# A change to a kernel

A Trainium2 kernel in Tile for eight cores. Each change is traced through the code before it is run; then its result is given, and at the end why.

## The inputs

From the reference program:

~~~python
kernel_name = 'mk_conv_attn_hybrid_d2_conv_nchw128_f0c822'
~~~

The reference program's inputs, by name, type and shape, before any split over the cores:

~~~text
x: bfloat16 [8, 128, 48, 48]
L0_conv_Wq: bfloat16 [128, 128]
L0_conv_bq: bfloat16 [128]
L0_conv_Wk: bfloat16 [128, 128]
L0_conv_bk: bfloat16 [128]
L0_conv_Wv: bfloat16 [128, 128]
L0_conv_bv: bfloat16 [128]
L0_conv_se_w1: bfloat16 [8, 128]
L0_conv_se_w2: bfloat16 [128, 8]
L0_conv_gamma: bfloat16 [1]
L1_ffn_router_w: bfloat16 [128, 8]
L1_ffn_router_b: bfloat16 [8]
L1_ffn_expert_w: bfloat16 [8, 128, 128]
L1_ffn_expert_b: bfloat16 [8, 128]
~~~

## The kernel

This version passes the check below.

~~~python
import heapq
from contextlib import ExitStack
from concourse import mybir, bass, masks
F32 = mybir.dt.float32
BF = mybir.dt.bfloat16
U32 = mybir.dt.uint32
ALU = mybir.AluOpType
ACT = mybir.ActivationFunctionType
N = 2304
C = 128
NB = N // 128
E = 8
L1_CHUNKS = [3] * 6
L2_CHUNKS = [3, 3, 3, 3, 3, 2, 1]
MAXB = 3
LOOKAHEAD = 2
def input_shard_spec():
    return {"x": (("core_a", "core_b", "hbm"), None, None, None)}
def spans(sizes):
    res, s = [], 0
    for n in sizes:
        res.append((s, n))
        s += n
    return res
def kernel(tc, ins, outs):
    nc = tc.nc
    out = outs[0]
    with ExitStack() as st:
        const = st.enter_context(tc.sbuf_pool(name="const", bufs=1))
        small = st.enter_context(tc.sbuf_pool(name="small", bufs=4))
        work = st.enter_context(tc.sbuf_pool(name="work", bufs=3))
        ppool = st.enter_context(tc.sbuf_pool(name="pp", bufs=8))
        ps_s = st.enter_context(tc.psum_pool(name="ps_s", bufs=3))
        ps_av = st.enter_context(tc.psum_pool(name="ps_av", bufs=2))
        ps_m = st.enter_context(tc.psum_pool(name="ps_m", bufs=3))
        def misc(shape, dt=F32):
            return ps_m.tile(shape, dt, name="misc", tag="misc")
        def load(name, shape, src, eng=None, dt=BF):
            tl = const.tile(shape, dt, name=name)
            (eng or nc.sync).dma_start(out=tl[:], in_=src)
            return tl
        x_sb = const.tile([C, N], BF, name="x_sb")
        xv = ins["x"].rearrange("b c h w -> (b c) (h w)")
        for k in range(6):
            nc.sync.dma_start(out=x_sb[:, k * 384:(k + 1) * 384], in_=xv[:, k * 384:(k + 1) * 384])
        warm = const.tile([C, 1], F32, name="warm")
        nc.vector.memset(warm[:], 0.0)
        nc.scalar.activation(warm[:], warm[:], ACT.Exp)
        blank = const.tile([C, 512], BF, name="blank")
        nc.vector.memset(blank[:], 0.0)
        def keep_warm(n, cols):
            wp = misc([C, 512])
            for _ in range(n):
                nc.tensor.matmul(wp[:, 0:cols], lhsT=blank[:, 0:128], rhs=blank[:, 0:cols], start=True, stop=True)
        wq = load("wq", [C, C], ins["L0_conv_Wq"][:, :])
        wk = load("wk", [C, C], ins["L0_conv_Wk"][:, :])
        bq = load("bq", [C, 1], ins["L0_conv_bq"][:].unsqueeze(1))
        wv = load("wv", [C, C], ins["L0_conv_Wv"][:, :])
        gam = load("gam", [C, 1], ins["L0_conv_gamma"][:].unsqueeze(0).to_broadcast([C, 1]))
        bv = load("bv", [C, 1], ins["L0_conv_bv"][:].unsqueeze(1))
        w1 = load("w1", [8, C], ins["L0_conv_se_w1"][:, :])
        w2 = load("w2", [C, 8], ins["L0_conv_se_w2"][:, :])
        rw = load("rw", [C, E], ins["L1_ffn_router_w"][:, :])
        rb = load("rb", [C, E], ins["L1_ffn_router_b"][:].unsqueeze(0).to_broadcast([C, E]))
        we = load("we", [C, E, C], ins["L1_ffn_expert_w"][:, :, :].rearrange("e d c -> d e c"))
        eb = load("eb", [E, C], ins["L1_ffn_expert_b"][:, :])
        gmat = const.tile([C, C], F32, name="gmat")
        nc.gpsimd.memset(gmat[:], 1.0 / 6.0)
        g3 = gmat[:].rearrange("p (q r) -> p q r", r=4)
        nc.gpsimd.affine_select(out=g3, in_=g3, pattern=[[-4, 32], [0, 4]], compare_op=ALU.is_ge, fill=0.0,
                                base=0, channel_multiplier=1)
        nc.gpsimd.affine_select(out=g3, in_=g3, pattern=[[4, 32], [0, 4]], compare_op=ALU.is_ge, fill=0.0,
                                base=3, channel_multiplier=-1)
        gmat2 = const.tile([C, C], F32, name="gmat2")
        nc.gpsimd.tensor_scalar(gmat2[:], gmat[:], 1.0 / 1536.0, None, op0=ALU.mult)
        epsc = const.tile([C, 3], F32, name="epsc")
        nc.gpsimd.memset(epsc[:], 0.0)
        nc.gpsimd.memset(epsc[:, 1:2], 1.5e-5)
        mhalf = const.tile([C, MAXB], F32, name="mhalf")
        nc.gpsimd.memset(mhalf[:], -0.5)
        ident = const.tile([C, C], BF, name="ident")
        masks.make_identity(nc, ident[:])
        identf = const.tile([C, C], F32, name="identf")
        nc.gpsimd.tensor_copy(identf[:], ident[:])
        iota8 = const.tile([C, E], U32, name="iota8")
        nc.gpsimd.iota(iota8[:], pattern=[[1, E]], base=0, channel_multiplier=0)
        v = const.tile([C, NB, 130], BF, name="v")
        nc.gpsimd.memset(v[:, :, 128:129], 1.0)
        s = const.tile([C, NB, 130], BF, name="s")
        nc.gpsimd.memset(s[:, :, 128:129], 1.0)
        stats = const.tile([C, 4, 6], F32, name="stats")
        for q, k in enumerate((0, 1, 4, 5)):
            nc.vector.bn_stats(stats[:, q, :], x_sb[:, k * 384:(k + 1) * 384])
        asum = const.tile([C, 2, 3], F32, name="asum")
        scrap = const.tile([C, 4, 384], BF, name="scrap")
        for q, k in enumerate((2, 3)):
            xs = x_sb[:, k * 384:(k + 1) * 384]
            nc.scalar.activation(scrap[:, 2 * q, :], xs, ACT.Identity, accum_out=asum[:, q, 0:1])
            nc.scalar.activation(scrap[:, 2 * q + 1, :], xs, ACT.Square, accum_out=asum[:, q, 1:2])
            nc.vector.tensor_scalar_mul(asum[:, q, 2:3], asum[:, q, 0:1], -1.0)
        mv = const.tile([C, 3], F32, name="mv")
        nc.vector.bn_aggr(mv[:, 0:2], stats[:].rearrange("p a b -> p (a b)"))
        nc.vector.scalar_tensor_tensor(mv[:, 1:2], mv[:, 0:1], mv[:, 0:1], mv[:, 1:2], op0=ALU.mult, op1=ALU.add)
        nc.vector.tensor_scalar_mul(mv[:, 2:3], mv[:, 0:1], -1.0)
        gps = misc([C, 3])
        def group_stats():
            nc.tensor.matmul(gps[:], lhsT=gmat[:], rhs=epsc[:], start=True, stop=False)
            for q in range(2):
                nc.tensor.matmul(gps[:], lhsT=gmat2[:], rhs=asum[:, q, :], start=False, stop=False)
            nc.tensor.matmul(gps[:], lhsT=gmat[:], rhs=mv[:], start=False, stop=True)
        aps = misc([C, C])
        at = const.tile([C, C], BF, name="at")
        ab = const.tile([C, 1], F32, name="ab")
        wvt = const.tile([C, C], BF, name="wvt")
        gst = const.tile([C, 3], F32, name="gst")
        ve = const.tile([C, 1], F32, name="ve")
        rstd = const.tile([C, 1], F32, name="rstd")
        xn = const.tile([C, N], BF, name="xn")
        def xn_chunk(k):
            sl = slice(k * 384, (k + 1) * 384)
            nc.vector.tensor_scalar(xn[:, sl], x_sb[:, sl], gst[:, 0:1], rstd[:, 0:1],
                                    op0=ALU.subtract, op1=ALU.mult)
        def fold_weights():
            nc.tensor.matmul(aps[:], lhsT=wq[:], rhs=wk[:], start=True, stop=True)
            nc.scalar.copy(at[:], aps[:])
            abps = misc([C, 1])
            nc.tensor.matmul(abps[:], lhsT=wk[:], rhs=bq[:], start=True, stop=True)
            nc.scalar.copy(ab[:], abps[:])
        def fold_values():
            wvps = misc([C, C], BF)
            nc.tensor.transpose(wvps[:], wv[:], ident[:])
            nc.vector.tensor_scalar_mul(wvt[:], wvps[:], gam[:, 0:1])
        g = const.tile([C, N], BF, name="g")
        def g_chunk(k):
            sl = slice(k * 384, (k + 1) * 384)
            gp = misc([C, 384])
            nc.tensor.matmul(gp[:], lhsT=at[:], rhs=xn[:, sl], start=True, stop=True)
            if k == 0:
                nc.scalar.activation(g[:, sl], gp[:], ACT.Identity, bias=ab[:, 0:1])
            else:
                nc.vector.tensor_scalar_add(g[:, sl], gp[:], ab[:, 0:1])
        def v_chunk(k):
            vp = misc([C, 3, C])
            for b in range(3):
                j = k * 3 + b
                nc.tensor.matmul(vp[:, b, :], lhsT=xn[:, j * 128:(j + 1) * 128], rhs=wvt[:], start=True, stop=True)
            nc.vector.tensor_copy(v[:, k * 3:(k + 1) * 3, 0:128], vp[:])
        xr = const.tile([C, N], F32, name="xr")
        xrt = const.tile([C, NB, C], F32, name="xrt")
        w1t = const.tile([C, 8], F32, name="w1t")
        w2t = const.tile([8, C], F32, name="w2t")
        ym = const.tile([C, 1], F32, name="ym")
        h1 = const.tile([8, 1], F32, name="h1")
        yr = const.tile([C, 1], F32, name="yr")
        alpha = const.tile([C, 1], F32, name="alpha")
        beta = const.tile([C, 1], F32, name="beta")
        def se_weights():
            w1ps = misc([C, 8], BF)
            nc.tensor.transpose(w1ps[:], w1[:], ident[0:8, 0:8])
            nc.vector.tensor_copy(w1t[:], w1ps[:])
            w2ps = misc([8, C], BF)
            nc.tensor.transpose(w2ps[:], w2[:], ident[:])
            nc.vector.tensor_copy(w2t[:], w2ps[:])
            nc.vector.tensor_add(ym[:], asum[:, 0, 0:1], asum[:, 1, 0:1])
            nc.vector.tensor_scalar(ym[:], ym[:], 1.0 / 2304.0, gst[:, 0:1], op0=ALU.mult, op1=ALU.subtract)
            nc.vector.scalar_tensor_tensor(ym[:], mv[:, 0:1], 2.0 / 3.0, ym[:], op0=ALU.mult, op1=ALU.add)
            nc.vector.tensor_mul(ym[:], ym[:], rstd[:])
        def se_hidden():
            h1p = misc([8, 1])
            nc.tensor.matmul(h1p[:], lhsT=w1t[:], rhs=ym[:], start=True, stop=True)
            nc.vector.tensor_scalar_max(h1[:], h1p[:], 0.0)
        def se_gate():
            h2p = misc([C, 1])
            nc.tensor.matmul(h2p[:], lhsT=w2t[:], rhs=h1[:], start=True, stop=True)
            ysig = const.tile([C, 1], F32, name="ysig")
            nc.scalar.activation(ysig[:], h2p[:], ACT.Tanh, scale=0.5)
            nc.vector.tensor_scalar(ysig[:], ysig[:], 0.5, 0.5, op0=ALU.mult, op1=ALU.add)
            nc.vector.tensor_mul(yr[:], ysig[:], rstd[:])
            nc.vector.tensor_scalar_add(alpha[:], yr[:], 1.0)
            gbv = const.tile([C, 1], F32, name="gbv")
            nc.vector.tensor_mul(gbv[:], gam[:], bv[:])
            nc.vector.scalar_tensor_tensor(beta[:], yr[:], gst[:, 2:3], gbv[:], op0=ALU.mult, op1=ALU.add)
            for k in range(6):
                sl = slice(k * 384, (k + 1) * 384)
                nc.gpsimd.tensor_scalar(xr[:, sl], x_sb[:, sl], alpha[:, 0:1], beta[:, 0:1],
                                        op0=ALU.mult, op1=ALU.add)
        def xr_chunk(k):
            xp = misc([C, 3, C])
            for b in range(3):
                j = k * 3 + b
                nc.tensor.transpose(xp[:, b, :], xr[:, j * 128:(j + 1) * 128], identf[:])
            nc.vector.tensor_copy(xrt[:, k * 3:(k + 1) * 3, :], xp[:])
        def norm_rows(src, b0, nb):
            mvb = small.tile([C, MAXB, 2], F32, name="mvb", tag="mvb")
            for b in range(nb):
                s6 = small.tile([C, 6], F32, name="s6", tag="s6")
                nc.vector.bn_stats(s6[:], src[:, b0 + b, :])
                nc.vector.bn_aggr(mvb[:, b, :], s6[:])
            ve_ = small.tile([C, MAXB], F32, name="ve_", tag="ve_")
            nc.vector.tensor_scalar_add(ve_[:, 0:nb], mvb[:, 0:nb, 1], 1e-5)
            rs = small.tile([C, MAXB], F32, name="rs", tag="rs")
            nc.gpsimd.tensor_tensor(rs[:, 0:nb], ve_[:, 0:nb], mhalf[:, 0:nb], op=ALU.pow)
            return mvb, rs
        t = const.tile([C, NB, C], F32, name="t")
        sT = const.tile([C, N], BF, name="sT")
        t2 = const.tile([C, NB, C], F32, name="t2")
        every = const.tile([C, 8, N], BF, name="every")
        rlall = const.tile([C, NB], F32, name="rlall")
        varall = const.tile([C, NB], F32, name="varall")
        ones = const.tile([C, 1], BF, name="ones")
        nc.gpsimd.memset(ones[:], 1.0)
        seen = const.tile([1, 8], F32, name="seen")
        mine = const.tile([1, 1], F32, name="mine")
        def pick_experts(hT, gates, nb):
            lp = misc([C, MAXB, E])
            for b in range(nb):
                nc.tensor.matmul(lp[:, b, :], lhsT=hT[:, b * 128:(b + 1) * 128], rhs=rw[:], start=True, stop=True)
            lg = small.tile([C, MAXB, E], F32, name="lg", tag="lg")
            nc.vector.tensor_add(lg[:, 0:nb], lp[:, 0:nb], rb[:].unsqueeze(1).to_broadcast([C, nb, E]))
            top = small.tile([C, MAXB, 8], F32, name="top", tag="top")
            idx = small.tile([C, MAXB, 8], U32, name="idx", tag="idx")
            for b in range(nb):
                nc.vector.max(top[:, b, :], lg[:, b, :])
            dd = small.tile([C, MAXB], F32, name="dd", tag="dd")
            nc.vector.tensor_sub(dd[:, 0:nb], top[:, 0:nb, 0], top[:, 0:nb, 1])
            th = small.tile([C, MAXB], F32, name="th", tag="th")
            nc.scalar.activation(th[:, 0:nb], dd[:, 0:nb], ACT.Tanh, scale=0.5)
            for b in range(nb):
                nc.vector.max_index(idx[:, b, :], top[:, b, :], lg[:, b, :])
            eq = small.tile([C, 2, MAXB, E], F32, name="eq", tag="eq")
            for r in range(2):
                nc.vector.tensor_tensor(eq[:, r, 0:nb], iota8[:].unsqueeze(1).to_broadcast([C, nb, E]),
                                        idx[:, 0:nb, r:r + 1].to_broadcast([C, nb, E]), op=ALU.is_equal)
            g2 = small.tile([C, 2, MAXB], F32, name="g2", tag="g2")
            nc.vector.tensor_scalar(g2[:, 0, 0:nb], th[:, 0:nb], 0.5, 0.5, op0=ALU.mult, op1=ALU.add)
            nc.vector.tensor_scalar(g2[:, 1, 0:nb], th[:, 0:nb], -0.5, 0.5, op0=ALU.mult, op1=ALU.add)
            nc.vector.tensor_mul(eq[:, :, 0:nb], eq[:, :, 0:nb],
                                 g2[:, :, 0:nb].unsqueeze(3).to_broadcast([C, 2, nb, E]))
            nc.vector.tensor_add(gates[:, 0:nb], eq[:, 0, 0:nb], eq[:, 1, 0:nb])
        def gather_to_out(cc, recv, part, sl):
            inc = cc.remote_dma_broadcast_einops(every[:, :, sl], part, remote_sem=recv, repeat="R p f -> S p R f")
            cc.wait_inc(recv, inc, acquire=[every[:, :, sl]])
            nc.sync.dma_start(out=out.rearrange("r c h w -> c r (h w)")[:, :, sl], in_=every[:, :, sl])
        def guard_count():
            ok = const.tile([C, NB], F32, name="ok")
            okb = const.tile([C, NB], BF, name="okb")
            nc.vector.tensor_scalar(ok[:], rlall[:], 1e-25, None, op0=ALU.is_ge)
            nc.vector.scalar_tensor_tensor(ok[:], rlall[:], 1e25, ok[:], op0=ALU.is_le, op1=ALU.mult)
            nc.vector.scalar_tensor_tensor(okb[:], varall[:], 2e-5, ok[:], op0=ALU.is_ge, op1=ALU.mult)
            fl = misc([1, NB])
            nc.tensor.matmul(fl[:], lhsT=ones[:], rhs=okb[:], start=True, stop=True)
            nc.vector.reduce_sum(mine[:], fl[:], axis=mybir.AxisListType.X)
        def guard_share():
            recv = cc.sems[len(L2_CHUNKS)]
            inc = cc.remote_dma_broadcast_einops(seen[:].unsqueeze(2), mine[:], remote_sem=recv,
                                                 repeat="R p f -> S p R f")
            cc.wait_inc(recv, inc, acquire=[seen[:]])
        def guard_flag():
            tot = const.tile([1, 1], F32, name="tot")
            nc.vector.reduce_sum(tot[:], seen[:], axis=mybir.AxisListType.X)
            bad = const.tile([1, 1], mybir.dt.int32, name="bad")
            nc.vector.tensor_scalar(bad[:], tot[:], 8.0 * N - 0.5, None, op0=ALU.is_lt)
            state["bad"] = bad
        def recompute():
            def attend(ib, queries, keys, vals):
                row, prow = xr, x_sb
                for k in range(6):
                    sp = ps_s.tile([C, 384], F32, name="sp", tag="sp")
                    nc.tensor.matmul(sp[:], lhsT=queries[:, bass.ds(ib * 128, 128)], rhs=keys[:, k * 384:(k + 1) * 384],
                                     start=True, stop=True)
                    nc.vector.tensor_copy(row[:, k * 384:(k + 1) * 384], sp[:])
                neg = small.tile([C, 1], F32, name="neg", tag="neg")
                nc.vector.reduce_max(neg[:], row[:], axis=mybir.AxisListType.X)
                nc.vector.tensor_scalar_mul(neg[:], neg[:], -1.0)
                nc.scalar.activation(prow[:], row[:], ACT.Exp, bias=neg[:, 0:1])
                av = ps_av.tile([C, MAXB, 129], F32, name="av", tag="av")
                for k in range(6):
                    tp = misc([C, 384], BF)
                    for b in range(3):
                        j = k * 3 + b
                        nc.tensor.transpose(tp[:, b * 128:(b + 1) * 128], prow[:, j * 128:(j + 1) * 128], ident[:])
                    pt = ppool.tile([C, 384], BF, name="p", tag="p")
                    nc.vector.tensor_copy(pt[:], tp[:])
                    for b in range(3):
                        j = k * 3 + b
                        nc.tensor.matmul(av[:, 0, :], lhsT=pt[:, b * 128:(b + 1) * 128], rhs=vals[:, j, 0:129],
                                         start=(j == 0), stop=(j == NB - 1))
                rl = small.tile([C, MAXB], F32, name="rl", tag="rl")
                nc.vector.reciprocal(rl[:, 0:1], av[:, 0, 128:129])
                return av, rl
            def normed_transpose(src, dst, dst_t):
                mvb, rs = norm_rows(src, 0, 1)
                nc.vector.tensor_scalar(dst, src[:, 0, :], mvb[:, 0, 0:1], rs[:, 0:1], op0=ALU.subtract, op1=ALU.mult)
                tp = misc([C, 384], BF)
                nc.tensor.transpose(tp[:, 0:128], dst, ident[:])
                nc.vector.tensor_copy(dst_t, tp[:, 0:128])
            tb = const.tile([C, 1, C], F32, name="tb")
            sb = const.tile([C, C], BF, name="sb")
            with tc.For_i(0, NB) as ib:
                av, rl = attend(ib, g, xn, v)
                nc.vector.scalar_tensor_tensor(tb[:, 0, :], av[:, 0, 0:128], rl[:, 0:1],
                                               xrt[:, bass.ds(ib, 1), :].rearrange("p a c -> p (a c)"),
                                               op0=ALU.mult, op1=ALU.add)
                nc.vector.tensor_copy(t[:, bass.ds(ib, 1), :], tb[:])
                normed_transpose(tb, sb[:], sT[:, bass.ds(ib * 128, 128)])
                nc.vector.tensor_copy(s[:, bass.ds(ib, 1), 0:128], sb[:].unsqueeze(1))
            with tc.For_i(0, NB) as ib:
                av, rl = attend(ib, sT, sT, s)
                nc.vector.scalar_tensor_tensor(tb[:, 0, :], av[:, 0, 0:128], rl[:, 0:1],
                                               t[:, bass.ds(ib, 1), :].rearrange("p a c -> p (a c)"),
                                               op0=ALU.mult, op1=ALU.add)
                hT = work.tile([C, 384], BF, name="hT", tag="hT")
                normed_transpose(tb, sb[:], hT[:, 0:128])
                gates = small.tile([C, MAXB, E], BF, name="gates", tag="gates")
                pick_experts(hT, gates, 1)
                gtp = misc([E, 384], BF)
                nc.tensor.transpose(gtp[:, 0:128], gates[:, 0, :], ident[:])
                gT = work.tile([E, 384], BF, name="gT", tag="gT")
                nc.scalar.copy(gT[:, 0:128], gtp[:, 0:128])
                yw = work.tile([C, E, C], BF, name="yw", tag="yw")
                zb = work.tile([C, MAXB, C], BF, name="z", tag="z")
                nc.vector.tensor_copy(zb[:, 0, :], tb[:, 0, :])
                for q in range(2):
                    yp = misc([C, 4, C])
                    nc.tensor.matmul(yp[:].rearrange("p e c -> p (e c)"), lhsT=hT[:, 0:128],
                                     rhs=we[:, q * 4:(q + 1) * 4, :].rearrange("p e c -> p (e c)"),
                                     start=True, stop=True)
                    nc.vector.tensor_tensor(yw[:, q * 4:(q + 1) * 4, :], yp[:],
                                            gates[:, 0, q * 4:(q + 1) * 4].unsqueeze(2).to_broadcast([C, 4, C]),
                                            op=ALU.mult)
                op = misc([C, MAXB, C])
                nc.tensor.matmul(op[:, 0, :], lhsT=eb[:], rhs=gT[:, 0:128], start=True, stop=False)
                nc.tensor.matmul(op[:, 0, :], lhsT=zb[:, 0, :], rhs=ident[:], start=False, stop=False)
                for e in range(E):
                    nc.tensor.matmul(op[:, 0, :], lhsT=yw[:, e, :], rhs=ident[:], start=False, stop=(e == E - 1))
                nc.scalar.copy(g[:, bass.ds(ib * 128, 128)], op[:, 0, :])
            with tc.collective(replica_groups=[list(range(8))], shared_outs=[every[:]], sems=1) as cc2:
                gather_to_out(cc2, cc2.sems[0], g[:], slice(0, N))
        def post1(k, b0, nb, av):
            rl = rlall[:, b0:b0 + nb]
            nc.vector.reciprocal(rl, av[:, 0:nb, 128])
            for b in range(nb):
                nc.vector.scalar_tensor_tensor(t[:, b0 + b, :], av[:, b, 0:128], rl[:, b:b + 1], xrt[:, b0 + b, :],
                                               op0=ALU.mult, op1=ALU.add)
            mvb, rs = norm_rows(t, b0, nb)
            nc.gpsimd.tensor_copy(varall[:, b0:b0 + nb], mvb[:, 0:nb, 1])
            for b in range(nb):
                nc.vector.tensor_scalar(s[:, b0 + b, 0:128], t[:, b0 + b, :], mvb[:, b, 0:1], rs[:, b:b + 1],
                                        op0=ALU.subtract, op1=ALU.mult)
            def transposes():
                tp = misc([C, 384], BF)
                for b in range(nb):
                    nc.tensor.transpose(tp[:, b * 128:(b + 1) * 128], s[:, b0 + b, 0:128], ident[:])
                nc.vector.tensor_copy(sT[:, b0 * 128:(b0 + nb) * 128], tp[:, 0:nb * 128])
            return [(5000, 200, transposes)]
        def post2(k, b0, nb, av, last):
            W = nb * 128
            rl = small.tile([C, MAXB], F32, name="rl", tag="rl")
            nc.vector.reciprocal(rl[:, 0:nb], av[:, 0:nb, 128])
            for b in range(nb):
                nc.vector.scalar_tensor_tensor(t2[:, b0 + b, :], av[:, b, 0:128], rl[:, b:b + 1], t[:, b0 + b, :],
                                               op0=ALU.mult, op1=ALU.add)
            mvb, rs = norm_rows(t2, b0, nb)
            hn = work.tile([C, MAXB, C], BF, name="hn", tag="hn")
            hT = work.tile([C, 384], BF, name="hT", tag="hT")
            gates = small.tile([C, MAXB, E], BF, name="gates", tag="gates")
            gT = work.tile([E, 384], BF, name="gT", tag="gT")
            oT = work.tile([C, 384], BF, name="oT", tag="oT")
            z = work.tile([C, MAXB, C], BF, name="z", tag="z")
            yws = [work.tile([C, E, C], BF, name="yw", tag="yw") for _ in range(nb)]
            for b in range(nb):
                nc.vector.tensor_scalar(hn[:, b, :], t2[:, b0 + b, :], mvb[:, b, 0:1], rs[:, b:b + 1],
                                        op0=ALU.subtract, op1=ALU.mult)
            if last:
                nc.gpsimd.tensor_copy(z[:, 0:nb, :], t2[:, b0:b0 + nb, :])
            def transposes():
                hp = misc([C, 384], BF)
                for b in range(nb):
                    nc.tensor.transpose(hp[:, b * 128:(b + 1) * 128], hn[:, b, :], ident[:])
                nc.scalar.copy(hT[:, 0:W], hp[:, 0:W])
            def router():
                pick_experts(hT, gates, nb)
            def gate_t():
                gtp = misc([E, 384], BF)
                for b in range(nb):
                    nc.tensor.transpose(gtp[:, b * 128:(b + 1) * 128], gates[:, b, :], ident[:])
                nc.scalar.copy(gT[:, 0:W], gtp[:, 0:W])
            def expert(b, q):
                def f():
                    yp = misc([C, 4, C])
                    nc.tensor.matmul(yp[:].rearrange("p e c -> p (e c)"), lhsT=hT[:, b * 128:(b + 1) * 128],
                                     rhs=we[:, q * 4:(q + 1) * 4, :].rearrange("p e c -> p (e c)"),
                                     start=True, stop=True)
                    nc.vector.tensor_tensor(yws[b][:, q * 4:(q + 1) * 4, :], yp[:],
                                            gates[:, b, q * 4:(q + 1) * 4].unsqueeze(2).to_broadcast([C, 4, C]),
                                            op=ALU.mult)
                return f
            def total(b):
                def f():
                    yw = yws[b]
                    nc.gpsimd.tensor_add(yw[:, 0:4], yw[:, 0:4], yw[:, 4:8])
                    nc.gpsimd.tensor_add(yw[:, 0:2], yw[:, 0:2], yw[:, 2:4])
                    nc.gpsimd.tensor_add(yw[:, 0], yw[:, 0], yw[:, 1])
                    nc.gpsimd.tensor_add(z[:, b, :], yw[:, 0], t2[:, b0 + b, :])
                return f
            def finish():
                op = misc([C, MAXB, C])
                for b in range(nb):
                    nc.tensor.matmul(op[:, b, :], lhsT=eb[:], rhs=gT[:, b * 128:(b + 1) * 128],
                                     start=(b == 0), stop=False)
                    nc.tensor.matmul(op[:, b, :], lhsT=z[:, b, :], rhs=ident[:], start=False,
                                     stop=(not last and b == nb - 1))
                    if last:
                        for e in range(E):
                            nc.tensor.matmul(op[:, b, :], lhsT=yws[b][:, e, :], rhs=ident[:], start=False,
                                             stop=(b == nb - 1 and e == E - 1))
                nc.scalar.copy(oT[:, 0:W], op[:, 0:nb, :].rearrange("p b c -> p (b c)"))
                gather_to_out(cc, cc.sems[k], oT[:, 0:W], slice(b0 * 128, (b0 + nb) * 128))
            d = 2600 + 800 * nb
            sched = [(d, 66 * nb, transposes), (d + 900, 20 * nb, router)]
            d += 2800 + 200 * nb
            sched.append((d + 700, 66 * nb, gate_t))
            gap = 700 if last else 1500
            for b in range(nb):
                for q in range(2):
                    sched.append((d, 262, expert(b, q)))
                    d += gap
                if not last:
                    sched.append((d - gap + 700, 0, total(b)))
            sched.append((d + 800, 660 * nb, finish) if last else (d + 1900, 132 * nb, finish))
            return sched
        steps = []
        for k, (b0, nb) in enumerate(spans(L1_CHUNKS)):
            steps += [(1, k, b0, nb, j) for j in range(NB)]
        for k, (b0, nb) in enumerate(spans(L2_CHUNKS)):
            steps += [(2, k, b0, nb, j) for j in range(NB)]
        ptiles = {}
        avs = {}
        def scores(i):
            layer, k, b0, nb, j = steps[i]
            W = nb * 128
            keys, queries = (xn, g) if layer == 1 else (sT, sT)
            sp = ps_s.tile([C, 384], F32, name="sp", tag="sp")
            nc.tensor.matmul(sp[:, 0:W], lhsT=keys[:, j * 128:(j + 1) * 128], rhs=queries[:, b0 * 128:b0 * 128 + W],
                             start=True, stop=True)
            p = ppool.tile([C, 384], BF, name="p", tag="p")
            nc.scalar.activation(p[:, 0:W], sp[:, 0:W], ACT.Exp, bias=(0.0 if layer == 1 else -128.0))
            ptiles[i] = p
        def accumulate(i):
            layer, k, b0, nb, j = steps[i]
            if j == 0:
                avs[layer, k] = ps_av.tile([C, MAXB, 129], F32, name="av", tag="av")
            av = avs[layer, k]
            p = ptiles.pop(i)
            vals = v if layer == 1 else s
            for b in range(nb):
                nc.tensor.matmul(av[:, b, :], lhsT=p[:, b * 128:(b + 1) * 128], rhs=vals[:, j, 0:129],
                                 start=(j == 0 and b == 0), stop=(j == NB - 1 and b == nb - 1))
        state = {}
        pending = []
        seq = [0]
        def due(time, cost, f):
            heapq.heappush(pending, (time, seq[0], cost, f))
            seq[0] += 1
        def step_cost(i):
            layer, k, b0, nb, j = steps[i]
            return max(66 * nb + nb * 66, 95 + 107 * nb)
        total = len(steps)
        with (tc.collective(replica_groups=[list(range(8))], shared_outs=[every[:], seen[:]],
                            sems=len(L2_CHUNKS) + 1) as cc,
              tc.manual_schedule(engines={mybir.EngineType.PE})):
            keep_warm(11, 512)
            group_stats()
            nc.vector.tensor_scalar(ve[:], gps[:, 0:1], gps[:, 2:3], gps[:, 1:2], op0=ALU.mult, op1=ALU.add)
            nc.vector.tensor_copy(gst[:], gps[:])
            nc.gpsimd.tensor_tensor(rstd[:], ve[:], mhalf[:, 0:1], op=ALU.pow)
            fold_weights()
            fold_values()
            keep_warm(6, 128)
            xn_chunk(0)
            g_chunk(0)
            v_chunk(0)
            xn_chunk(1)
            scores(0)
            scores(1)
            xn_chunk(2)
            for k in range(3, 6):
                due(200 + 900 * (k - 3), 0, (lambda k: lambda: xn_chunk(k))(k))
            for n, k in enumerate(range(1, 6)):
                due(250 + 1100 * n, 200, (lambda k: lambda: v_chunk(k))(k))
            due(1000, 140, se_weights)
            due(2600, 20, se_hidden)
            due(3600, 20, se_gate)
            for k in range(6):
                due(6000 + 1000 * k, 400, (lambda k: lambda: xr_chunk(k))(k))
            for k in range(1, 6):
                due(6200 + 7000 * (k - 1), 200, (lambda k: lambda: g_chunk(k))(k))
            clock = 0
            for i in range(total):
                if i + LOOKAHEAD < total:
                    scores(i + LOOKAHEAD)
                room = 330
                while pending and pending[0][0] <= clock and room > 0:
                    _, _, cost, f = heapq.heappop(pending)
                    f()
                    clock += cost
                    room -= cost
                layer, k, b0, nb, j = steps[i]
                accumulate(i)
                clock += step_cost(i)
                if j == NB - 1:
                    av = avs.pop((layer, k))
                    if layer == 1:
                        new = post1(k, b0, nb, av)
                        if k == len(L1_CHUNKS) - 1:
                            new += [(4800, 20, guard_count), (6500, 0, guard_share), (14000, 0, guard_flag)]
                    else:
                        new = post2(k, b0, nb, av, k >= len(L2_CHUNKS) - 3)
                    for d, cost, f in new:
                        due(clock + d, cost, f)
            while pending:
                heapq.heappop(pending)[3]()
        with tc.If(nc.values_load(state["bad"][:], min_val=0, max_val=1) != 0, preferred_fallthrough_block=False):
            recompute()
~~~

## The check

Each version is built for the chip and then run in the instruction-level simulator with its race detector on. The run must end, and the outputs must be finite and agree with the reference within bounds. A version can fail by a data race, a semaphore race, a deadlock, NaN or inf, wrong values, a read of memory that it has not written, or a refusal by the build. The simulator fills memory that was never written with NaN and refuses most reads of bytes that still belong to an earlier tile. Tile gives a tile its slot at its first write; tiles of one tag take their slots in the order in which the code first writes them, while other ready work may be reordered; a deadlock over slots is found when the kernel is built. The race detector takes semaphore waits and drains, with what follows from them, as order. Queue order serves between TensorE's matmuls and transposes, except in the row-tile case below; on another engine it does not order a compute instruction's write after an earlier compute instruction's read, whatever the distance. It also counts as data races, when nothing orders them, two engines on one PSUM bank and 32-partition quadrant, reads included; two matmuls from different row tiles of one tiling mode into one bank and quadrant; and two Pool instructions in which different Q7 cores both read or both write the same 16 partitions, the cores being counted from each operand's start partition. A wait on an engine's compute instruction covers its earlier compute instructions. Most reads of SBUF or PSUM bytes last written under another tensor's name are refused, padding included.

## Change 1, to the kernel above

~~~diff
--- before.py
+++ after.py
@@ -1,4 +1,3 @@
-import heapq
 from contextlib import ExitStack
 from concourse import mybir, bass, masks
 F32 = mybir.dt.float32
@@ -29,6 +28,7 @@
         const = st.enter_context(tc.sbuf_pool(name="const", bufs=1))
         small = st.enter_context(tc.sbuf_pool(name="small", bufs=4))
         work = st.enter_context(tc.sbuf_pool(name="work", bufs=3))
+        ywpool = st.enter_context(tc.sbuf_pool(name="yw", bufs=7))
         ppool = st.enter_context(tc.sbuf_pool(name="pp", bufs=8))
         ps_s = st.enter_context(tc.psum_pool(name="ps_s", bufs=3))
         ps_av = st.enter_context(tc.psum_pool(name="ps_av", bufs=2))
@@ -63,7 +63,10 @@
         rw = load("rw", [C, E], ins["L1_ffn_router_w"][:, :])
         rb = load("rb", [C, E], ins["L1_ffn_router_b"][:].unsqueeze(0).to_broadcast([C, E]))
         we = load("we", [C, E, C], ins["L1_ffn_expert_w"][:, :, :].rearrange("e d c -> d e c"))
-        eb = load("eb", [E, C], ins["L1_ffn_expert_b"][:, :])
+        eb = const.tile([C, C], BF, name="eb")
+        nc.gpsimd.memset(eb[:], 0.0)
+        nc.sync.dma_start(out=eb[0:E, :], in_=ins["L1_ffn_expert_b"][:, :])
+        gTs = const.tile([C, 3, 384], BF, name="gTs")
         gmat = const.tile([C, C], F32, name="gmat")
         nc.gpsimd.memset(gmat[:], 1.0 / 6.0)
         g3 = gmat[:].rearrange("p (q r) -> p q r", r=4)
@@ -207,6 +210,7 @@
         every = const.tile([C, 8, N], BF, name="every")
         rlall = const.tile([C, NB], F32, name="rlall")
         varall = const.tile([C, NB], F32, name="varall")
+        nc.gpsimd.memset(gTs[:], 0.0)
         ones = const.tile([C, 1], BF, name="ones")
         nc.gpsimd.memset(ones[:], 1.0)
         seen = const.tile([1, 8], F32, name="seen")
@@ -236,7 +240,10 @@
             nc.vector.tensor_scalar(g2[:, 1, 0:nb], th[:, 0:nb], -0.5, 0.5, op0=ALU.mult, op1=ALU.add)
             nc.vector.tensor_mul(eq[:, :, 0:nb], eq[:, :, 0:nb],
                                  g2[:, :, 0:nb].unsqueeze(3).to_broadcast([C, 2, nb, E]))
-            nc.vector.tensor_add(gates[:, 0:nb], eq[:, 0, 0:nb], eq[:, 1, 0:nb])
+            g32 = small.tile([C, MAXB, E], F32, name="g32", tag="g32")
+            nc.vector.tensor_add(g32[:, 0:nb], eq[:, 0, 0:nb], eq[:, 1, 0:nb])
+            nc.gpsimd.tensor_copy(gates[:, 0:nb], g32[:, 0:nb])
+            return g32
         def gather_to_out(cc, recv, part, sl):
             inc = cc.remote_dma_broadcast_einops(every[:, :, sl], part, remote_sem=recv, repeat="R p f -> S p R f")
             cc.wait_inc(recv, inc, acquire=[every[:, :, sl]])
@@ -312,22 +319,16 @@
                 hT = work.tile([C, 384], BF, name="hT", tag="hT")
                 normed_transpose(tb, sb[:], hT[:, 0:128])
                 gates = small.tile([C, MAXB, E], BF, name="gates", tag="gates")
-                pick_experts(hT, gates, 1)
+                g32 = pick_experts(hT, gates, 1)
                 gtp = misc([E, 384], BF)
                 nc.tensor.transpose(gtp[:, 0:128], gates[:, 0, :], ident[:])
-                gT = work.tile([E, 384], BF, name="gT", tag="gT")
-                nc.scalar.copy(gT[:, 0:128], gtp[:, 0:128])
-                yw = work.tile([C, E, C], BF, name="yw", tag="yw")
+                gT = gTs[:, 0, :]
+                nc.scalar.copy(gT[0:E, 0:128], gtp[:, 0:128])
+                yw = ywpool.tile([C, E, C], BF, name="yw", tag="yw")
                 zb = work.tile([C, MAXB, C], BF, name="z", tag="z")
                 nc.vector.tensor_copy(zb[:, 0, :], tb[:, 0, :])
                 for q in range(2):
-                    yp = misc([C, 4, C])
-                    nc.tensor.matmul(yp[:].rearrange("p e c -> p (e c)"), lhsT=hT[:, 0:128],
-                                     rhs=we[:, q * 4:(q + 1) * 4, :].rearrange("p e c -> p (e c)"),
-                                     start=True, stop=True)
-                    nc.vector.tensor_tensor(yw[:, q * 4:(q + 1) * 4, :], yp[:],
-                                            gates[:, 0, q * 4:(q + 1) * 4].unsqueeze(2).to_broadcast([C, 4, C]),
-                                            op=ALU.mult)
+                    gated(yw, hT, g32, 0, q, False)
                 op = misc([C, MAXB, C])
                 nc.tensor.matmul(op[:, 0, :], lhsT=eb[:], rhs=gT[:, 0:128], start=True, stop=False)
                 nc.tensor.matmul(op[:, 0, :], lhsT=zb[:, 0, :], rhs=ident[:], start=False, stop=False)
@@ -352,9 +353,23 @@
                 for b in range(nb):
                     nc.tensor.transpose(tp[:, b * 128:(b + 1) * 128], s[:, b0 + b, 0:128], ident[:])
                 nc.vector.tensor_copy(sT[:, b0 * 128:(b0 + nb) * 128], tp[:, 0:nb * 128])
-            return [(5000, 200, transposes)]
-        def post2(k, b0, nb, av, last):
+            return [(4400, 200, transposes, 0)]
+        def gated(yw, hT, g32, b, q, on_act):
+            yp = misc([C, 4, C])
+            nc.tensor.matmul(yp[:].rearrange("p e c -> p (e c)"), lhsT=hT[:, b * 128:(b + 1) * 128],
+                             rhs=we[:, q * 4:(q + 1) * 4, :].rearrange("p e c -> p (e c)"), start=True, stop=True)
+            if on_act:
+                for e in range(4):
+                    nc.scalar.activation(yw[:, q * 4 + e, :], yp[:, e, :], ACT.Copy,
+                                         scale=g32[:, b, q * 4 + e:q * 4 + e + 1])
+            else:
+                nc.vector.tensor_tensor(yw[:, q * 4:(q + 1) * 4, :], yp[:],
+                                        g32[:, b, q * 4:(q + 1) * 4].unsqueeze(2).to_broadcast([C, 4, C]),
+                                        op=ALU.mult)
+        def post2(k, b0, nb, av):
             W = nb * 128
+            tail = len(L2_CHUNKS) - 1 - k
+            on_pe = (2,) if tail >= 3 else (0, 1, 2)
             rl = small.tile([C, MAXB], F32, name="rl", tag="rl")
             nc.vector.reciprocal(rl[:, 0:nb], av[:, 0:nb, 128])
             for b in range(nb):
@@ -364,37 +379,31 @@
             hn = work.tile([C, MAXB, C], BF, name="hn", tag="hn")
             hT = work.tile([C, 384], BF, name="hT", tag="hT")
             gates = small.tile([C, MAXB, E], BF, name="gates", tag="gates")
-            gT = work.tile([E, 384], BF, name="gT", tag="gT")
+            gT = gTs[:, k % 3, :]
             oT = work.tile([C, 384], BF, name="oT", tag="oT")
             z = work.tile([C, MAXB, C], BF, name="z", tag="z")
-            yws = [work.tile([C, E, C], BF, name="yw", tag="yw") for _ in range(nb)]
+            yws = [ywpool.tile([C, E, C], BF, name="yw", tag="yw") for _ in range(nb)]
+            state = {}
             for b in range(nb):
                 nc.vector.tensor_scalar(hn[:, b, :], t2[:, b0 + b, :], mvb[:, b, 0:1], rs[:, b:b + 1],
                                         op0=ALU.subtract, op1=ALU.mult)
-            if last:
-                nc.gpsimd.tensor_copy(z[:, 0:nb, :], t2[:, b0:b0 + nb, :])
             def transposes():
                 hp = misc([C, 384], BF)
                 for b in range(nb):
                     nc.tensor.transpose(hp[:, b * 128:(b + 1) * 128], hn[:, b, :], ident[:])
                 nc.scalar.copy(hT[:, 0:W], hp[:, 0:W])
+                for b in range(nb):
+                    if b in on_pe:
+                        nc.gpsimd.tensor_copy(z[:, b, :], t2[:, b0 + b, :])
             def router():
-                pick_experts(hT, gates, nb)
+                state["g32"] = pick_experts(hT, gates, nb)
             def gate_t():
                 gtp = misc([E, 384], BF)
                 for b in range(nb):
                     nc.tensor.transpose(gtp[:, b * 128:(b + 1) * 128], gates[:, b, :], ident[:])
-                nc.scalar.copy(gT[:, 0:W], gtp[:, 0:W])
+                nc.scalar.copy(gT[0:E, 0:W], gtp[:, 0:W])
             def expert(b, q):
-                def f():
-                    yp = misc([C, 4, C])
-                    nc.tensor.matmul(yp[:].rearrange("p e c -> p (e c)"), lhsT=hT[:, b * 128:(b + 1) * 128],
-                                     rhs=we[:, q * 4:(q + 1) * 4, :].rearrange("p e c -> p (e c)"),
-                                     start=True, stop=True)
-                    nc.vector.tensor_tensor(yws[b][:, q * 4:(q + 1) * 4, :], yp[:],
-                                            gates[:, b, q * 4:(q + 1) * 4].unsqueeze(2).to_broadcast([C, 4, C]),
-                                            op=ALU.mult)
-                return f
+                return lambda: gated(yws[b], hT, state["g32"], b, q, tail <= 1 and q == 1)
             def total(b):
                 def f():
                     yw = yws[b]
@@ -405,29 +414,27 @@
                 return f
             def finish():
                 op = misc([C, MAXB, C])
+                mms = [(op[:, 0:nb, :].rearrange("p b c -> p (b c)"), eb[:], gT[:, 0:W])]
                 for b in range(nb):
-                    nc.tensor.matmul(op[:, b, :], lhsT=eb[:], rhs=gT[:, b * 128:(b + 1) * 128],
-                                     start=(b == 0), stop=False)
-                    nc.tensor.matmul(op[:, b, :], lhsT=z[:, b, :], rhs=ident[:], start=False,
-                                     stop=(not last and b == nb - 1))
-                    if last:
-                        for e in range(E):
-                            nc.tensor.matmul(op[:, b, :], lhsT=yws[b][:, e, :], rhs=ident[:], start=False,
-                                             stop=(b == nb - 1 and e == E - 1))
+                    mms.append((op[:, b, :], z[:, b, :], ident[:]))
+                    if b in on_pe:
+                        mms += [(op[:, b, :], yws[b][:, e, :], ident[:]) for e in range(E)]
+                for n, (o, lhsT, rhs) in enumerate(mms):
+                    nc.tensor.matmul(o, lhsT=lhsT, rhs=rhs, start=(n == 0), stop=(n == len(mms) - 1))
                 nc.scalar.copy(oT[:, 0:W], op[:, 0:nb, :].rearrange("p b c -> p (b c)"))
                 gather_to_out(cc, cc.sems[k], oT[:, 0:W], slice(b0 * 128, (b0 + nb) * 128))
-            d = 2600 + 800 * nb
-            sched = [(d, 66 * nb, transposes), (d + 900, 20 * nb, router)]
-            d += 2800 + 200 * nb
-            sched.append((d + 700, 66 * nb, gate_t))
-            gap = 700 if last else 1500
+            d = 2600 + 700 * nb
+            sched = [(d, 66 * nb, transposes, 0), (d + 1000, 20 * nb, router, 0)]
+            d += 2900 + 200 * nb
+            sched.append((d + 800, 66 * nb, gate_t, 0))
+            gap = 700 if tail <= 2 else 1000
             for b in range(nb):
                 for q in range(2):
-                    sched.append((d, 262, expert(b, q)))
+                    sched.append((d, 262, expert(b, q), tail > 2))
                     d += gap
-                if not last:
-                    sched.append((d - gap + 700, 0, total(b)))
-            sched.append((d + 800, 660 * nb, finish) if last else (d + 1900, 132 * nb, finish))
+                if b not in on_pe:
+                    sched.append((d - gap + 700, 0, total(b), tail > 2))
+            sched.append((d + 700, 66 * nb + 528 * len([b for b in range(nb) if b in on_pe]), finish, tail > 2))
             return sched
         steps = []
         for k, (b0, nb) in enumerate(spans(L1_CHUNKS)):
@@ -458,10 +465,11 @@
                                  start=(j == 0 and b == 0), stop=(j == NB - 1 and b == nb - 1))
         state = {}
         pending = []
-        seq = [0]
-        def due(time, cost, f):
-            heapq.heappush(pending, (time, seq[0], cost, f))
-            seq[0] += 1
+        seq = []
+        def due(time, cost, f, held=0):
+            pending.append((time, len(seq), cost, f, held))
+            pending.sort(key=lambda e: e[:2])
+            seq.append(0)
         def step_cost(i):
             layer, k, b0, nb, j = steps[i]
             return max(66 * nb + nb * 66, 95 + 107 * nb)
@@ -499,13 +507,19 @@
             for i in range(total):
                 if i + LOOKAHEAD < total:
                     scores(i + LOOKAHEAD)
+                layer, k, b0, nb, j = steps[i]
                 room = 330
-                while pending and pending[0][0] <= clock and room > 0:
-                    _, _, cost, f = heapq.heappop(pending)
+                quiet = layer == 2 and j < 7
+                for entry in list(pending):
+                    time, _, cost, f, held = entry
+                    if time > clock or room <= 0:
+                        break
+                    if held and quiet:
+                        continue
+                    pending.remove(entry)
                     f()
                     clock += cost
                     room -= cost
-                layer, k, b0, nb, j = steps[i]
                 accumulate(i)
                 clock += step_cost(i)
                 if j == NB - 1:
@@ -513,12 +527,12 @@
                     if layer == 1:
                         new = post1(k, b0, nb, av)
                         if k == len(L1_CHUNKS) - 1:
-                            new += [(4800, 20, guard_count), (6500, 0, guard_share), (14000, 0, guard_flag)]
+                            new += [(5600, 20, guard_count, 0), (8000, 0, guard_share, 0), (16000, 0, guard_flag, 0)]
                     else:
-                        new = post2(k, b0, nb, av, k >= len(L2_CHUNKS) - 3)
-                    for d, cost, f in new:
-                        due(clock + d, cost, f)
+                        new = post2(k, b0, nb, av)
+                    for d, cost, f, held in new:
+                        due(clock + d, cost, f, held)
             while pending:
-                heapq.heappop(pending)[3]()
+                pending.pop(0)[3]()
         with tc.If(nc.values_load(state["bad"][:], min_val=0, max_val=1) != 0, preferred_fallthrough_block=False):
             recompute()
~~~

### Trace

1. Diff in order.
   - `heapq` is dropped.
   - Pool `ywpool` (7 bufs) is added.
   - `eb` becomes a zeroed [128,128] tile with rows 0..7 loaded by DMA. `gTs` [128,3,384] replaces the rotating `gT` and is zeroed on Pool.
   - `pick_experts` writes fp32 `g32`, casts it on Pool into `gates`, and returns `g32`.
   - Recompute uses `gTs[:, 0, :]`, `ywpool` and `gated`.
   - `post1` transposes move from 5000 to 4400.
   - `gated` may run on ScalarE.
   - `post2` takes `tail`/`on_pe` instead of `last`, a local `state`, z copies inside `transposes`, one wide bias matmul in `finish`, and new times with a held flag.
   - `pending` becomes a sorted list; held entries are skipped while `quiet`.
   - The guard times change.

2. `heapq`: do any uses remain? The push is now `pending.append` plus a sort on `e[:2]`. The pops are `pending.remove(entry)` and `pending.pop(0)[3]`. Index 3 of `(time, len(seq), cost, f, held)` is `f`. `len(seq)` is unique, so comparisons end before the lambdas. All producers return 4-tuples: `post1`, the guard entries, `sched`. The early `due` calls use the default `held=0`. No use is left.

3. Who writes `eb` rows 8..127 and `gTs` rows 8..127 before the 128-row contraction? `nc.gpsimd.memset(eb[:], 0.0)` covers all rows, then the DMA writes `eb[0:E, :]`, an overlapping write that Tile orders. `nc.gpsimd.memset(gTs[:], 0.0)` precedes every `nc.scalar.copy(gT[0:E, 0:W], ...)` in the code, and both write the same tile name. Rows 8..127 contribute 0·0, not NaN. The operands are SBUF bf16 starting at partition 0, legal for each engine used.

4. Bias matmul: out `op[:, 0:nb, :]` is [128, W], W at most 384 fp32 = 1536 bytes, inside one 2 KiB bank. `mms[0]` has `start=(n == 0)` and writes every column later accumulated. The Trainium skill's PSUM page says the first matmul clears the bank's bits and later ones accumulate where bits are set. All of b=0..nb-1 is therefore set by n=0, and z and yw add onto it. The count for nb=3, tail≥3 is 1+3+8=12, the last stopping at n=11. For nb=3, tail=2 it is 1+3+24=28. The sum is bias + z + experts.

5. Is z complete for each b? For tail≥3, `on_pe=(2,)`: z[:,2] is copied from t2 in `transposes`, and z[:,0], z[:,1] come from `total(0)`, `total(1)`, which add yw and t2. For tail≤2 every b below nb is in `on_pe`, so z is a copy and eight yw matmuls follow. No residual is added twice or missed.

6. Does the local `state` in `post2` break `guard_flag`? `router` stores `state["g32"]` in the local dict and `expert` reads that dict when called. `guard_flag` is nested in `kernel` and writes the outer `state["bad"]`, which `values_load` reads. They are separate dicts, each consistent.

7. Can an expert run before its router? nb=3: transposes 4700, router 5700, first expert 8200, gate_t 9000, last expert 13200, finish 14900. For nb=1: 3300, 4300, 6400, 7200, 7100, 7800. Times rise along every dependency. The scan goes in time order and breaks at the first late entry or spent room, so only held ones are overtaken. The unheld members of a chunk (transposes, router, gate_t) are inputs to the held ones. `total(b)` comes 700 after expert(b,1), held alike. The order holds.

8. Does holding let a later chunk overrun slots? In layer 2, nb=3, a step costs 416, so a chunk is 7488 plus about 2754 of scheduled work, near 10200. Chunk 3 is the last held one: experts at T3+8200 onward, finish T3+14900. Chunk 5 is quiet for 7·309=2163 from about T3+10200, then opens at about T3+12500 and ends near T3+17800, so finish(3) runs in it. Chunk 4's unheld experts begin at T4+8200, near T3+18400. Even overlapped, k=3 and k=4 hold six yw slots of seven. Chunks 4, 5 and 6 together hold 3+2+1=6. A first write needing an eighth slot while its releaser stands behind it on the TensorE order does not arise.

9. z slots (3): first written in transposes(k), freed by finish(k). transposes(3) comes near T0+30600+4700, finish(0) near T0+14900 plus a hold of a few thousand. transposes(6), at T6+3300, follows finish(3), since T6 is past chunk 5. hT lasts from transposes to the last expert, with the same margin. g32 and gates have four slots.

10. `gTs[:, k % 3, :]`: could gate_t(3) overwrite slot 0 before finish(0) is traced? gate_t(3) is at T3+9000, about T0+39600, against roughly T0+15000 to 18000 for finish(0). gate_t(6) uses slot 0 against k=3, at T6+7000, after finish(3). Within that code order Tile adds the read-then-write wait.

11. `post1` at 4400: is sT blocks 15..17 written before scores key 15? That read is traced at layer-2 j=13, clock at least T+5408. The transposes become due by j=11 (4576), with no other entry to spend the 330 room ahead of them. The `quiet` rule does not touch held=0. The three transposes are traced two steps ahead, earlier than before the change. guard_count at 5600 follows.

12. ScalarE branch for tail≤1, q=1: `activation(yw, yp, ACT.Copy, scale=g32[:, b, e:e+1])`. Input is PSUM fp32, output SBUF bf16, scale an fp32 [128,1]. The skill's ScalarE page allows a per-partition pointer scale. q=0 on VectorE writes disjoint columns 0..3 from another misc bank. Tile orders the four reads of yp after the matmul, and the bank's next use after them.

13. Pool cast: `gates` from `g32`, SBUF to SBUF, same partitions, so no core crosses. The transpose waits for it. VectorE multiplies yp by fp32 `g32`, at least as exact as the bf16 gates.

14. Recompute: `gated` is defined before `recompute()` is called. `gT[0:E, 0:128]` is sliced from an access pattern, `eb` has 128 rows to match, and yw is written in full by q=0,1.

15. Guards: share at 8000 follows count at 5600, and flag at 16000 follows. Each runs once on its own semaphore index 7, and all precede the final load because the list drains.

16. Space: `ywpool` adds 14336−6144=8192 bytes, gTs trades evenly with the old gT slots, and g32 adds a few hundred. The large tiles come to about 102 KiB and the rest to some 40 KiB, far below 208 KiB.

17. Weighing: the riskiest new access is the 128-row bias matmul over `eb` and `gTs`, closed by the two memsets. The reordering through held entries is closed by the times in steps 7 to 10. No fault was found, so the forecast is a pass, with residual risk in slot timing.

Verdict before the run: it passes the check (chance of passing: 84 in 100).

### Result

The version passed the check.

## Why change 1 passed

A near version read memory that it had not written, or went out of bounds:

~~~text
concourse.bass_interp.WorkerFailure: Worker process crashed during simulation: 1 (exit code 1), 2 (exit code 1), 3 (exit code 1), 4 (exit code 1), 5 (exit code 1), 6 (exit code 1), 7 (exit code 1), 8 (exit code 1)
Worker 1 raised RuntimeError: Attempt to read data for sbuf tensor sT_217 (id: 53) accessed memory that's uninitialized
(The other workers' errors are in this exception's `raised`, and on stderr.)
~~~

From that version to this one:

~~~diff
--- before.py
+++ after.py
@@ -354,5 +354,5 @@
                     nc.tensor.transpose(tp[:, b * 128:(b + 1) * 128], s[:, b0 + b, 0:128], ident[:])
                 nc.vector.tensor_copy(sT[:, b0 * 128:(b0 + nb) * 128], tp[:, 0:nb * 128])
-            return [(5000, 200, transposes, 0)]
+            return [(4400, 200, transposes, 0)]
         def gated(yw, hT, g32, b, q, on_act):
             yp = misc([C, 4, C])
~~~

Most fragile is when the last layer-1 chunk's `transposes` is called: only that call writes blocks 15 to 17 of `sT` before layer 2 reads them. Tile orders accesses by how the code writes them, so a read written ahead of its write gets no wait.

Call T the clock when that chunk ends. Each step of the first layer-2 chunk costs max(66·3+66·3, 95+107·3) = 416. At iteration j, `scores(i + LOOKAHEAD)` comes before the pending scan, so key block 15 is read at j=13, ahead of that iteration's scan. The last useful scan is at j=12, with the clock at T+4992.

With `(5000, 200, transposes, 0)` the entry misses that scan by 8 and is called at j=13 (T+5408), after the read. This matches the message that `sT_217` was read uninitialized; the message names the tensor, so block 15 as the first bad read is likely. With `(4400, 200, transposes, 0)` it is due at j=11 (T+4576), two iterations earlier.

The kernel before the change also used 5000 and passed. There `guard_count` stood at 4800 with cost 20: called at j=12, it moved the clock to T+5012, so the transposes came due in the same scan. Here `guard_count` is at 5600, so that push is gone. The deciding rule comes from the code and from Tile's ordering by code order.

On a chip. No chip run of this version is shown, and a pass in the simulator leaves that open.

The trace in hindsight. Step 11 decided it: it set the j=13 read of key block 15 against the j=11 call, with correct numbers. It did not show why 5000 had sufficed before, and step 17 named the bias matmul as the riskiest access instead.

Two figures and one statement are false. Step 7, for nb=1, ends its list with "7100, 7800", the last expert and `finish`; `d` ends at 7800 and `finish` is scheduled at `d + 700`, which is 8500. Step 10: "at T6+7000"; `gate_t` of the one-block chunk is due 7200 after T6. Step 15 says that each guard runs "on its own semaphore index 7"; only `guard_share` uses that semaphore, and `guard_count` and `guard_flag` use none of `cc.sems`. None of the three changes an order.

The pass settles the slot doubts of steps 8 and 9 when the kernel is built, and in simulation the `gTs` reuse of step 10 and the 128-row operands of steps 3 and 4. The recompute branch of step 14 is not shown to have run.

To carry over. When a change moves or re-prices entries in a clock-driven emission order, recompute at which iteration each write is called against the lookahead reads of the same buffer. Include clock pushes that came from an unrelated entry.
